# A change to a kernel

A Trainium2 kernel in Tile for eight cores. Each change is traced through the code before it is run; then its result is given, and at the end why.

## The reference

~~~python
import numpy as np
import jax
import jax.numpy as jnp
def _softmax(x, axis=-1):
    return jax.nn.softmax(x, axis=axis)
def _gelu(x):
    return jax.nn.gelu(x, approximate=True)
def _silu(x):
    return jax.nn.silu(x)
def _sigmoid(x):
    return jax.nn.sigmoid(x)
def _layernorm(x, axis=-1, eps=1e-05):
    m = jnp.mean(x, axis=axis, keepdims=True)
    v = jnp.var(x, axis=axis, keepdims=True)
    return (x - m) / jnp.sqrt(v + eps)
def _scatter_add(tgt, idx, src, axis=0):
    return tgt.at[idx].add(src)
def _segment_sum(src, seg, n):
    return jax.ops.segment_sum(src, seg, n)
kernel_name = 'mk_seq_postln_d1_jaxref_r8_97cdf3'
def setup_float32(seed: int=0):
    np.random.seed(seed)
    _w = jnp.asarray
    def _L0_attn_setup():
        import jax, jax.numpy as jnp
        import numpy as np
        D = 128
        B, L = (4, 1024)
        EPS = 1e-06
        key = jax.random.key(0)
        ks = jax.random.split(key, 5)
        scale = 0.02
        X = jax.random.normal(ks[0], (B, L, D), dtype=jnp.float32)
        Wq = jax.random.normal(ks[1], (D, D), dtype=jnp.float32) * scale
        Wk = jax.random.normal(ks[2], (D, D), dtype=jnp.float32) * scale
        Wv = jax.random.normal(ks[3], (D, D), dtype=jnp.float32) * scale
        Wc = jax.random.normal(ks[4], (D, D), dtype=jnp.float32) * scale
        return {'X': X, 'Wq': Wq, 'Wk': Wk, 'Wv': Wv, 'Wc': Wc}
    _L0_attn_in = _L0_attn_setup()
    def _L0_ffn_setup():
        import jax, jax.numpy as jnp
        import numpy as np
        B, S, D, F, E, TOP_K = (4, 256, 128, 512, 8, 2)
        LN_EPS = 1e-05
        key = jax.random.key(0)
        ks = jax.random.split(key, 4)
        sc = lambda fan_in: 1.0 / np.sqrt(fan_in)
        return {'x': jax.random.normal(ks[0], (B, S, D), jnp.float32), 'W1': jax.random.normal(ks[1], (E, D, F), jnp.float32) * sc(D), 'b1': jnp.zeros((E, F), jnp.float32), 'W2': jax.random.normal(ks[2], (E, F, D), jnp.float32) * sc(F), 'b2': jnp.zeros((E, D), jnp.float32), 'Wr': jax.random.normal(ks[3], (D, E), jnp.float32) * sc(D), 'br': jnp.zeros((E,), jnp.float32), 'gamma': jnp.ones((D,), jnp.float32), 'beta': jnp.zeros((D,), jnp.float32)}
    _L0_ffn_in = _L0_ffn_setup()
    _d = {'L0_attn_X': _L0_attn_in['X'], 'L0_attn_Wq': _L0_attn_in['Wq'], 'L0_attn_Wk': _L0_attn_in['Wk'], 'L0_attn_Wv': _L0_attn_in['Wv'], 'L0_attn_Wc': _L0_attn_in['Wc'], 'L0_ffn_W1': _L0_ffn_in['W1'], 'L0_ffn_b1': _L0_ffn_in['b1'], 'L0_ffn_W2': _L0_ffn_in['W2'], 'L0_ffn_b2': _L0_ffn_in['b2'], 'L0_ffn_Wr': _L0_ffn_in['Wr'], 'L0_ffn_br': _L0_ffn_in['br'], 'L0_ffn_gamma': _L0_ffn_in['gamma'], 'L0_ffn_beta': _L0_ffn_in['beta']}
    _x0 = _d['L0_attn_X']
    _d['L0_attn_X'] = jax.random.normal(jax.random.fold_in(jax.random.key(0), 1), (8, 256, 128), dtype=_x0.dtype)
    del _x0
    return _d
def reference_float32(L0_attn_X, L0_attn_Wq, L0_attn_Wk, L0_attn_Wv, L0_attn_Wc, L0_ffn_W1, L0_ffn_b1, L0_ffn_W2, L0_ffn_b2, L0_ffn_Wr, L0_ffn_br, L0_ffn_gamma, L0_ffn_beta):
    def _L0_attn_ref(X, Wq, Wk, Wv, Wc):
        import jax, jax.numpy as jnp
        import numpy as np
        D = 128
        B, L = (4, 1024)
        EPS = 1e-06
        V = jnp.einsum('bld,de->ble', X, Wv)
        K = jnp.exp(jnp.einsum('bld,de->ble', X, Wk))
        K_factor = jnp.cumsum(K, axis=1) + EPS
        S = jnp.cumsum(K * V, axis=1) / K_factor
        Q = jax.nn.sigmoid(jnp.einsum('bld,de->ble', X, Wq))
        O = S * Q
        return jnp.einsum('bld,de->ble', O, Wc)
    def _L0_ffn_ref(x, W1, b1, W2, b2, Wr, br, gamma, beta):
        import jax, jax.numpy as jnp
        import numpy as np
        B, S, D, F, E, TOP_K = (4, 256, 128, 512, 8, 2)
        LN_EPS = 1e-05
        b, s, d = x.shape
        e = Wr.shape[1]
        rw = jax.nn.softmax(x.mean(axis=1) @ Wr + br, axis=-1)
        x_flat = x.reshape(-1, d)
        rw_tok = jnp.repeat(rw, s, axis=0)
        tk_w, tk_i = jax.lax.top_k(rw_tok, TOP_K)
        tk_w = jax.nn.softmax(tk_w, axis=-1)
        h = jax.nn.gelu(jnp.einsum('nd,edf->enf', x_flat, W1) + b1[:, None, :], approximate=False)
        expert_out = jnp.einsum('enf,efd->end', h, W2) + b2[:, None, :]
        onehot = jax.nn.one_hot(tk_i, e, dtype=x.dtype)
        cw = jnp.einsum('nk,nke->ne', tk_w, onehot)
        out = jnp.einsum('ne,end->nd', cw, expert_out).reshape(b, s, d)
        y = out + x
        mu = y.mean(axis=-1, keepdims=True)
        var = y.var(axis=-1, keepdims=True)
        return (y - mu) / jnp.sqrt(var + LN_EPS) * gamma + beta
    x = L0_attn_X
    x = _layernorm(x + _L0_attn_ref(x, L0_attn_Wq, L0_attn_Wk, L0_attn_Wv, L0_attn_Wc), axis=-1)
    x = _layernorm(x + _L0_ffn_ref(x, L0_ffn_W1, L0_ffn_b1, L0_ffn_W2, L0_ffn_b2, L0_ffn_Wr, L0_ffn_br, L0_ffn_gamma, L0_ffn_beta), axis=-1)
    return x
_drawn_inputs = setup_float32
def setup_float32(seed=0):
    import zlib
    import numpy as np
    out = dict(_drawn_inputs(seed))
    spreads = {'L0_ffn_b1': (0.0, 0.341),
     'L0_ffn_b2': (0.0, 0.278),
     'L0_ffn_br': (0.0, 0.1),
     'L0_ffn_gamma': (1.0, 0.2),
     'L0_ffn_beta': (0.0, 0.1)}
    factors = {'L0_attn_Wq': 8.0, 'L0_attn_Wk': 8.0, 'L0_attn_Wv': 8.0, 'L0_attn_Wc': 8.0}
    for name, (base, spread) in spreads.items():
        noise = np.random.default_rng([zlib.crc32(name.encode()), seed]).standard_normal(out[name].shape)
        drawn = base * np.exp(spread * noise) if base else spread * noise
        out[name] = jnp.asarray(drawn.astype(out[name].dtype))
    for name, factor in factors.items():
        out[name] = (out[name] * factor).astype(out[name].dtype)
    return out
def setup_inputs():
    return {k: jnp.asarray(v).astype(jnp.bfloat16) for k, v in setup_float32(0).items()}
def reference(**inputs):
    out = reference_float32(**{k: v.astype(jnp.float32) for k, v in inputs.items()})
    return jax.tree.map(lambda v: v.astype(jnp.bfloat16), out)
~~~

## The kernel

This version passes the check below.

~~~python
from concourse import bass, mybir
from concourse.libnrt import (
    PhysicalAddress,
    get_dma_mask_from_physical,
    logical_to_physical_core_id,
)
AF = mybir.ActivationFunctionType
OP = mybir.AluOpType
F32 = mybir.dt.float32
BF = mybir.dt.bfloat16
U32 = mybir.dt.uint32
ET = mybir.EngineType
def input_shard_spec():
    return {"L0_attn_X": (("core_a", "core_b", "hbm"), None, None)}
def kernel(tc, ins, outs):
    nc = tc.nc
    out = outs[0]
    X = ins["L0_attn_X"]
    P = 128
    with (
        tc.sbuf_pool(name="sb", bufs=1) as sb,
        tc.psum_pool(name="ps", bufs=1) as ps,
    ):
        def T(shape, dt, name):
            return sb.tile(shape, dt, name=name, tag=name)
        def PT(shape, dt, name, tag):
            return ps.tile(shape, dt, name=name, tag=tag)
        every = T([P, 2, 4, 2, P], BF, "every")
        mine = T([P, 2, P], BF, "mine")
        ident = T([P, P], BF, "ident")
        cen = T([P, P], BF, "cen")
        ones = T([P, P], BF, "ones")
        ui = T([P, P], BF, "ui")
        us = T([P, P], BF, "us")
        epsln = T([P, 1], F32, "epsln")
        half = T([P, 1], F32, "half")
        x = T([P, 2, P], BF, "x")
        wk = T([P, P], BF, "wk")
        wv = T([P, P], BF, "wv")
        wq = T([P, P], BF, "wq")
        wc = T([P, P], BF, "wc")
        wr = T([P, 8], BF, "wr")
        brz = T([P, 8], BF, "brz")
        b1z = T([P, 256], BF, "b1z")
        b2z = T([P, P], BF, "b2z")
        bez = T([P, P], BF, "bez")
        gam = T([P, P], BF, "gam")
        w1 = T([P, 8 * 512], BF, "w1")
        w1v = w1[:].rearrange("d (e f) -> d e f", e=8)
        w2 = T([P, 8, 2, 256], BF, "w2")
        w2f = w2[:].rearrange("f e g c -> f (e g c)")
        manual = tc.manual_schedule()
        manual.__enter__()
        nc.sync.dma_start(out=x[:], in_=X[0].rearrange("(p j) d -> p j d", j=2))
        nc.sync.dma_start(out=wk[:], in_=ins["L0_attn_Wk"][:, :])
        nc.sync.dma_start(out=wq[:], in_=ins["L0_attn_Wq"][:, :])
        nc.sync.dma_start(out=wv[:], in_=ins["L0_attn_Wv"][:, :])
        nc.scalar.preload_act_table_set("natural_log_exp_and_others")
        for q in range(4):
            e2 = slice(2 * q, 2 * q + 2)
            nc.sync.dma_start(out=w1v[:, e2], in_=ins["L0_ffn_W1"][e2].rearrange("e d f -> d e f"))
        for q in range(4):
            e2 = slice(2 * q, 2 * q + 2)
            nc.sync.dma_start(out=w2[:, e2],
                              in_=ins["L0_ffn_W2"][e2].rearrange("e (g f b) d -> f e g (b d)", b=2, g=2))
        nc.vector.memset(ident[:], 0.0)
        nc.vector.memset(ones[:], 1.0)
        nc.vector.memset(epsln[:], 1e-5)
        nc.vector.memset(half[:], 0.5)
        for t in (brz, b1z, b2z, bez):
            nc.vector.memset(t[:], 0.0)
        nc.gpsimd.dma_start(out=wc[:], in_=ins["L0_attn_Wc"][:, :])
        nc.gpsimd.affine_select(out=ident[:], in_=ident[:], pattern=[[-1, P]],
                                compare_op=OP.not_equal, fill=1.0, base=0, channel_multiplier=1)
        nc.gpsimd.dma_start(out=wr[:], in_=ins["L0_ffn_Wr"][:, :])
        nc.gpsimd.affine_select(out=ui[:], in_=ones[:], pattern=[[1, P]],
                                compare_op=OP.is_ge, fill=0.0, base=0, channel_multiplier=-1)
        nc.gpsimd.affine_select(out=us[:], in_=ones[:], pattern=[[1, P]],
                                compare_op=OP.is_gt, fill=0.0, base=0, channel_multiplier=-1)
        nc.gpsimd.dma_start(out=b1z[0:16, :], in_=ins["L0_ffn_b1"].rearrange("e (g f) -> (e g) f", g=2))
        nc.gpsimd.dma_start(out=brz[0:1, :], in_=ins["L0_ffn_br"][:].unsqueeze(0))
        nc.gpsimd.dma_start(out=bez[0:1, :], in_=ins["L0_ffn_beta"][:].unsqueeze(0))
        nc.gpsimd.dma_start(out=gam[:], in_=ins["L0_ffn_gamma"][:].unsqueeze(0).to_broadcast([P, P]))
        nc.gpsimd.dma_start(out=b2z[0:8, :], in_=ins["L0_ffn_b2"][:, :])
        xtp = [PT([P, P], BF, f"xtp{j}", ("b0", "b3")[j]) for j in range(2)]
        xT = T([P, 2, P], BF, "xT")
        for j in range(2):
            nc.tensor.transpose(xtp[j][:], x[:, j], ident[:])
        for j in range(2):
            nc.vector.tensor_copy(xT[:, j], xtp[j][:])
        nc.vector.tensor_scalar(cen[:], ident[:], -1.0 / P, None, OP.add)
        kp = [PT([P, P], F32, f"kp{j}", ("b1", "b4")[j]) for j in range(2)]
        for j in range(2):
            nc.tensor.matmul(kp[j][:], xT[:, j], wk[:], start=True, stop=True)
        qp = PT([P, 2, P], F32, "qp", "b2")
        nc.tensor.matmul(qp[:], wq[:], xT[:], start=True, stop=True)
        vp = PT([P, 2, P], F32, "vp", "b7")
        for j in range(2):
            nc.tensor.matmul(vp[:, j], xT[:, j], wv[:], start=True, stop=True)
        K = T([P, 2, P], BF, "K")
        for j in range(2):
            nc.scalar.activation(K[:, j], kp[j][:], AF.Exp)
        eq = T([P, 2, P], F32, "eq")
        nc.scalar.activation(eq[:], qp[:], AF.Exp, scale=-1.0)
        wneg = T([P, P], F32, "wneg")
        wm = T([P, 1], F32, "wm")
        nc.scalar.activation(wneg[:], wc[:], AF.Copy, scale=-(2.0 ** -47), accum_out=wm[:])
        wcs = T([P, P], BF, "wcs")
        nc.scalar.activation(wcs[:], wc[:], AF.Identity, scale=2.0 ** -40, bias=wm[:])
        e1 = T([P, 2, P], F32, "e1")
        nc.vector.tensor_scalar(e1[:], eq[:], 2.0 ** 40, 1.0, OP.min, OP.add)
        KV = T([P, 2, P], BF, "KV")
        nc.vector.tensor_tensor(KV[:, 0], K[:, 0], vp[:, 0], OP.mult)
        cd = [PT([P, P], F32, f"cd{j}", ("b3", "b1")[j]) for j in range(2)]
        cn = [PT([P, P], F32, f"cn{j}", ("b5", "b6")[j]) for j in range(2)]
        z = [PT([P, P], F32, f"z{j}", ("b0", "b4")[j]) for j in range(2)]
        def cums(dst, src):
            nc.tensor.matmul(dst[0][:], src[:, 0], ui[:], start=True, stop=False)
            nc.tensor.matmul(dst[0][:], src[:, 1], us[:], start=False, stop=True)
            nc.tensor.matmul(dst[1][:], src[:, 0], ui[:], start=True, stop=False)
            nc.tensor.matmul(dst[1][:], src[:, 1], ui[:], start=False, stop=True)
        cums(cd, K)
        for j in range(2):
            nc.tensor.matmul(z[j][:], xT[:, j], cen[:], start=True, stop=False)
        wT = PT([P, P], BF, "wT", "b2")
        nc.tensor.transpose(wT[:], wcs[:], ident[:])
        den = T([P, 2, P], F32, "den")
        lnd = T([P, 2, P], F32, "lnd")
        rden = T([P, 2, P], F32, "rden")
        O = T([P, 2, P], BF, "O")
        for j in range(2):
            nc.vector.scalar_tensor_tensor(den[:, j], cd[j][:], 1e-6, e1[:, j], OP.add, OP.mult)
        for j in range(2):
            nc.scalar.activation(lnd[:, j], den[:, j], AF.Ln, scale=2.0 ** -40)
        for j in range(2):
            nc.scalar.activation(rden[:, j], lnd[:, j], AF.Exp, scale=-1.0)
        nc.vector.tensor_tensor(KV[:, 1], K[:, 1], vp[:, 1], OP.mult)
        cums(cn, KV)
        fl = PT([P, P], F32, "fl", "b7")
        def fill(n):
            for _ in range(n):
                nc.tensor.matmul(fl[:], ones[:], ident[:], start=True, stop=True)
        wTs = T([P, P], BF, "wTs")
        nc.vector.tensor_copy(wTs[:], wT[:])
        ab = PT([P, 2, 8], F32, "ab", "b3")
        nc.tensor.matmul(ab[:, 0], cen[:], wr[:], start=True, stop=True)
        nc.tensor.matmul(ab[:, 1], wTs[:], wr[:], start=True, stop=True)
        abh = T([P, 2, 8], BF, "abh")
        abl = T([P, 2, 8], BF, "abl")
        nc.vector.tensor_copy(abh[:], ab[:])
        fill(5)
        for j in range(2):
            nc.vector.tensor_tensor(O[:, j], rden[:, j], cn[j][:], OP.mult)
            nc.tensor.matmul(z[j][:], O[:, j], wcs[:], start=False, stop=True)
        nc.vector.tensor_tensor(abl[:], ab[:], abh[:], OP.subtract)
        zw = PT([P, 2, 8], F32, "zw", "b1")
        for j in range(2):
            nc.tensor.matmul(zw[:, j], xT[:, j], abh[:, 0], start=True, stop=False)
            nc.tensor.matmul(zw[:, j], xT[:, j], abl[:, 0], start=False, stop=False)
            nc.tensor.matmul(zw[:, j], O[:, j], abh[:, 1], start=False, stop=False)
            nc.tensor.matmul(zw[:, j], O[:, j], abl[:, 1], start=False, stop=True)
        zws = T([P, 2, 8], F32, "zws")
        nc.scalar.activation(zws[:], zw[:], AF.Copy, scale=1.0 / 256)
        st = T([P, 2, 6], F32, "st")
        mv = T([P, 2, 2], F32, "mv")
        lv = T([P, 2], F32, "lv")
        rs = T([P, 2], F32, "rs")
        x1 = T([P, 2, P], BF, "x1")
        for j in range(2):
            nc.vector.bn_stats(st[:, j], z[j][:])
        for j in range(2):
            nc.vector.bn_aggr(mv[:, j], st[:, j])
        nc.scalar.activation(lv[:], mv[:, :, 1], AF.Ln, bias=epsln[:])
        nc.scalar.activation(rs[:], lv[:], AF.Exp, scale=-0.5)
        nc.scalar.preload_act_table_set("gelu_and_others")
        for j in range(2):
            nc.vector.tensor_scalar(x1[:, j], z[j][:], rs[:, j:j + 1], None, OP.mult)
        lg = PT([P, 8], F32, "lg", "b2")
        nc.tensor.matmul(lg[:], ones[:], brz[:], start=True, stop=False)
        fill(7)
        for j in range(2):
            nc.tensor.matmul(lg[:], rs[:, j:j + 1].to_broadcast([P, P]), zws[:, j], start=False, stop=(j == 1))
        fill(2)
        x1p = PT([P, 2, P], BF, "x1p", "b3")
        x1T = T([P, 256], BF, "x1T")
        for j in range(2):
            nc.tensor.transpose(x1p[:, j], x1[:, j], ident[:])
        fill(6)
        mx = T([P, 8], F32, "mx")
        nc.vector.max(mx[:], lg[:])
        ix = T([P, 8], U32, "ix")
        nc.vector.max_index(ix[:], mx[:], lg[:])
        dl = T([P, 8], F32, "dl")
        nc.vector.tensor_scalar(dl[:], mx[:], mx[:, 0:1], 0.5, OP.subtract, OP.mult)
        nc.vector.tensor_copy(x1T[:].rearrange("d (j s q) -> d s j q", j=2, s=2),
                              x1p[:].rearrange("d s (q j) -> d s j q", j=2))
        y = [PT([P, P], F32, f"y{j}", ("b5", "b6")[j]) for j in range(2)]
        xa = PT([P, 2, P], F32, "xa", "b7")
        for j in range(2):
            nc.tensor.matmul(y[j][:], x1T[:, j * P:(j + 1) * P], ident[:], start=True, stop=False)
        why = "max_index over eight values gives 0..7"
        def reg(k, eng):
            return nc.values_load(ix[0:1, k:k + 1], engines=[eng], min_val=0, max_val=7,
                                  skip_runtime_bounds_check_because=why)
        th = T([P, 8], F32, "th")
        nc.scalar.activation(th[:], dl[:], AF.Tanh)
        w1s = T([P, 2, 512], BF, "w1s")
        eg = [reg(k, ET.Pool) for k in range(2)]
        for k in range(2):
            nc.gpsimd.tensor_copy(w1s[:, k], w1[:, bass.ds(eg[k] * 512, 512)])
        ev = [reg(0, ET.DVE), None]
        omt = T([P, 8], F32, "omt")
        nc.vector.tensor_scalar(omt[:], th[:], -1.0, 1.0, OP.mult, OP.add)
        rom = T([P, 8], F32, "rom")
        nc.vector.reciprocal(rom[:], omt[:])
        ex = T([P, 8], F32, "ex")
        sume = T([P, 1], F32, "sume")
        nc.vector.scalar_tensor_tensor(ex[:], th[:], 1.0, rom[:], OP.add, OP.mult, accum_out=sume[:])
        rsum = T([P, 1], F32, "rsum")
        nc.vector.reciprocal(rsum[:], sume[:])
        dp = T([P, 1], F32, "dp")
        nc.vector.scalar_tensor_tensor(dp[:], ex[:, 0:1], ex[:, 1:2], rsum[:], OP.subtract, OP.mult)
        ev[1] = reg(1, ET.DVE)
        hp = {}
        h = {}
        def hidden(j, k, ep):
            c = 2 * j + k
            hp[c] = PT([P, 2, 2, P], F32, f"hp{c}", ("b0", "b4", "b2", "b3")[c])
            h[c] = T([P, 2, 2, P], BF, f"h{c}")
            pick = ident[:, bass.ds(ep * 2, 2)].unsqueeze(2).to_broadcast([P, 2, P])
            for b in range(2):
                nc.tensor.matmul(hp[c][:, :, b], b1z[:].rearrange("r (f b) -> r f b", b=2)[:, :, b], pick,
                                 start=(b == 0), stop=False)
            for i in range(4):
                if j == 0:
                    cols = w1[:].rearrange("d (c b) -> d c b", b=2)[:, bass.ds(ep * 256 + (i // 2) * P, P), i % 2]
                else:
                    cols = w1s[:, k, (i // 2) * 256:(i // 2 + 1) * 256].rearrange("d (f b) -> d f b", b=2)[:, :, i % 2]
                nc.tensor.matmul(hp[c][:, i // 2, i % 2], cols, x1T[:, j * P:(j + 1) * P], start=False, stop=(i == 3))
        def gelu(c):
            nc.scalar.activation(h[c][:], hp[c][:], AF.Gelu)
        w2s = T([P, 2, 512], BF, "w2s")
        def outp(j, k):
            c = 2 * j + k
            for i in range(4):
                nc.tensor.matmul(y[j][:], h[c][:, i // 2, i % 2], w2s[:, k, i * P:(i + 1) * P], start=False,
                                 stop=(k == 1 and i == 3))
        cw = T([P, 1], BF, "cw")
        def outb(j):
            nc.tensor.matmul(y[j][:], cw[:].to_broadcast([P, P]), b2z[:], start=False, stop=False)
        ep = [None, None]
        ep[0] = reg(0, ET.PE)
        hidden(0, 0, ep[0])
        ep[1] = reg(1, ET.PE)
        hidden(0, 1, ep[1])
        gelu(0)
        tw = T([P, 1], F32, "tw")
        nc.scalar.activation(tw[:], dp[:], AF.Tanh, scale=0.5)
        w01 = T([P, 2], F32, "w01")
        nc.vector.tensor_scalar(w01[:, 0:1], tw[:], 0.5, 0.5, OP.mult, OP.add)
        nc.vector.tensor_scalar(w01[:, 1:2], tw[:], -0.5, 0.5, OP.mult, OP.add)
        for k in range(2):
            nc.vector.tensor_scalar(w2s[:, k], w2f[:, bass.ds(ev[k] * 512, 512)], w01[:, k:k + 1], None, OP.mult)
        cwa = T([P, 2], F32, "cwa")
        for k in range(2):
            nc.gpsimd.tensor_tensor(cwa[:, k:k + 1], ident[:, bass.ds(eg[k], 1)], w01[:, k:k + 1], OP.mult)
        nc.gpsimd.tensor_tensor(cw[:], cwa[:, 0:1], cwa[:, 1:2], OP.add)
        gelu(1)
        hidden(1, 0, ep[0])
        gelu(2)
        for j in range(2):
            nc.tensor.matmul(xa[:, j], x1T[:, j * P:(j + 1) * P], ident[:], start=True, stop=False)
            nc.tensor.matmul(xa[:, j], ones[:], bez[:], start=False, stop=True)
        hidden(1, 1, ep[1])
        gelu(3)
        outp(0, 0)
        outb(0)
        outp(0, 1)
        outp(1, 0)
        outb(1)
        outp(1, 1)
        nc.scalar.preload_act_table_set("sqrt_and_others")
        st2 = T([P, 2, 6], F32, "st2")
        mv2 = T([P, 2, 2], F32, "mv2")
        s2 = T([P, 2], F32, "s2")
        es2 = T([P, 2], F32, "es2")
        g = T([P, 2, P], F32, "g")
        v = T([P, 2, P], F32, "v")
        st3 = T([P, 2, 6], F32, "st3")
        mv3 = T([P, 2, 2], F32, "mv3")
        r3 = T([P, 2], F32, "r3")
        t2 = T([P, 2], F32, "t2")
        s3 = T([P, 2], F32, "s3")
        def c(j):
            return slice(j, j + 1)
        def stat_y(j):
            nc.vector.bn_stats(st2[:, j], y[j][:])
            nc.vector.bn_aggr(mv2[:, j], st2[:, j])
            if j == 0:
                nc.vector.tensor_scalar(t2[:, c(j)], mv2[:, j, 1:2], 1e-5, None, OP.add)
                nc.gpsimd.tensor_tensor(s2[:, c(j)], t2[:, c(j)], half[:], OP.pow)
            else:
                nc.scalar.activation(s2[:, c(j)], mv2[:, j, 1:2], AF.Sqrt, bias=epsln[:])
        def make_g(j):
            nc.vector.scalar_tensor_tensor(g[:, j], y[j][:], mv2[:, j, 0:1], gam[:], OP.subtract, OP.mult)
            nc.vector.tensor_scalar(es2[:, c(j)], mv2[:, j, 1:2], 1e-5, 1e-5, OP.add, OP.mult)
        def make_v(j):
            nc.vector.scalar_tensor_tensor(v[:, j], xa[:, j], s2[:, c(j)], g[:, j], OP.mult, OP.add)
        def finish(j):
            nc.vector.reciprocal(r3[:, c(j)], s3[:, c(j)])
            nc.vector.tensor_scalar(mine[:, j], v[:, j], mv3[:, j, 0:1], r3[:, c(j)], OP.subtract, OP.mult)
        def root3(j):
            nc.scalar.activation(s3[:, c(j)], mv3[:, j, 1:2], AF.Sqrt, bias=es2[:, c(j)])
        stat_y(0)
        make_g(0)
        stat_y(1)
        make_v(0)
        make_g(1)
        nc.vector.bn_stats(st3[:, 0], v[:, 0])
        make_v(1)
        nc.vector.bn_aggr(mv3[:, 0], st3[:, 0])
        root3(0)
        nc.vector.bn_stats(st3[:, 1], v[:, 1])
        nc.vector.bn_aggr(mv3[:, 1], st3[:, 1])
        root3(1)
        finish(0)
        finish(1)
        manual.__exit__(None, None, None)
        o = out.rearrange("(m h) (q j s) d -> (h q) j m (s d)", h=2, j=2, s=2)
        with tc.collective(replica_groups=[list(range(8))], shared_outs=[every[:]], sems=4) as cc:
            for j in range(2):
                for arm in tc.SwitchCoreId([ET.Pool] if j == 0 else [ET.Pool, ET.SP], n=512):
                    rank = arm.logical % 8
                    root = logical_to_physical_core_id(arm.logical - rank, arm.node_id_4, trn_type="TRN2")
                    pa = PhysicalAddress.from_phys(root, node_id=arm.node_id_4)
                    mask = get_dma_mask_from_physical(arm.pa.phys, root)
                    far = rank // 4
                    hq = slice(64 * (rank % 2), 64 * (rank % 2) + 64)
                    for t in range(2):
                        cc.remote_dma(every[hq, j, rank // 2, t], mine[64 * t:64 * t + 64, j],
                                      remote_sem=cc.sems[2 * j + far],
                                      pid=pa.pnc, routing_id=pa.rid, dma_engine_mask=mask)
                    if rank == 0 and j == 1:
                        for jj, far in ((0, 0), (0, 1), (1, 0), (1, 1)):
                            total = sum(
                                get_dma_mask_from_physical(
                                    logical_to_physical_core_id(arm.logical + r, arm.node_id_4, trn_type="TRN2"), root
                                ).bit_count()
                                for r in range(4 * far, 4 * far + 4)
                            )
                            m2 = slice(2 * far, 2 * far + 2)
                            part = every[:, jj, m2]
                            cc.wait_inc(cc.sems[2 * jj + far], 2 * total, acquire=[part])
                            nc.sync.dma_start(out=o[:, jj, m2], in_=part.rearrange("q r s d -> q r (s d)"))
~~~

## The check

Each version is built for the chip and then run in the instruction-level simulator with its race detector on. The run must end, and the outputs must be finite and agree with the reference within bounds. A version can fail by a data race, a semaphore race, a deadlock, NaN or inf, wrong values, a read of memory that it has not written, or a refusal by the build. The simulator fills memory that was never written with NaN and refuses most reads of bytes that still belong to an earlier tile. Tile gives a tile its slot at its first write; tiles of one tag take their slots in the order in which the code first writes them, while other ready work may be reordered; a deadlock over slots is found when the kernel is built. The race detector takes semaphore waits and drains, with what follows from them, as order. Queue order serves between TensorE's matmuls and transposes, except in the row-tile case below; on another engine it does not order a compute instruction's write after an earlier compute instruction's read, whatever the distance. It also counts as data races, when nothing orders them, two engines on one PSUM bank and 32-partition quadrant, reads included; two matmuls from different row tiles of one tiling mode into one bank and quadrant; and two Pool instructions in which different Q7 cores both read or both write the same 16 partitions, the cores being counted from each operand's start partition. A wait on an engine's compute instruction covers its earlier compute instructions. Most reads of SBUF or PSUM bytes last written under another tensor's name are refused, padding included.

## Change 1, to the kernel above

~~~diff
--- before.py
+++ after.py
@@ -51,37 +51,43 @@
         w2f = w2[:].rearrange("f e g c -> f (e g c)")
         manual = tc.manual_schedule()
         manual.__enter__()
+        nc.vector.memset(ident[:], 0.0)
+        nc.vector.memset(ones[:], 1.0)
+        for t in (brz, b1z, b2z, bez):
+            nc.vector.memset(t[:], 0.0)
         nc.sync.dma_start(out=x[:], in_=X[0].rearrange("(p j) d -> p j d", j=2))
         nc.sync.dma_start(out=wk[:], in_=ins["L0_attn_Wk"][:, :])
         nc.sync.dma_start(out=wq[:], in_=ins["L0_attn_Wq"][:, :])
         nc.sync.dma_start(out=wv[:], in_=ins["L0_attn_Wv"][:, :])
         nc.scalar.preload_act_table_set("natural_log_exp_and_others")
-        for q in range(4):
+        nc.sync.dma_start(out=wc[:], in_=ins["L0_attn_Wc"][:, :])
+        def load_w1(q):
             e2 = slice(2 * q, 2 * q + 2)
             nc.sync.dma_start(out=w1v[:, e2], in_=ins["L0_ffn_W1"][e2].rearrange("e d f -> d e f"))
-        for q in range(4):
+        def load_w2(q):
             e2 = slice(2 * q, 2 * q + 2)
             nc.sync.dma_start(out=w2[:, e2],
                               in_=ins["L0_ffn_W2"][e2].rearrange("e (g f b) d -> f e g (b d)", b=2, g=2))
-        nc.vector.memset(ident[:], 0.0)
-        nc.vector.memset(ones[:], 1.0)
+        load_w1(0)
+        nc.sync.dma_start(out=wr[:], in_=ins["L0_ffn_Wr"][:, :])
+        load_w1(1)
+        nc.sync.dma_start(out=brz[0:1, :], in_=ins["L0_ffn_br"][:].unsqueeze(0))
+        load_w1(2)
+        nc.sync.dma_start(out=b1z[0:16, :], in_=ins["L0_ffn_b1"].rearrange("e (g f) -> (e g) f", g=2))
+        load_w1(3)
+        nc.sync.dma_start(out=bez[0:1, :], in_=ins["L0_ffn_beta"][:].unsqueeze(0))
+        for q in range(4):
+            load_w2(q)
+        nc.sync.dma_start(out=b2z[0:8, :], in_=ins["L0_ffn_b2"][:, :])
+        nc.sync.dma_start(out=gam[:], in_=ins["L0_ffn_gamma"][:].unsqueeze(0).to_broadcast([P, P]))
         nc.vector.memset(epsln[:], 1e-5)
         nc.vector.memset(half[:], 0.5)
-        for t in (brz, b1z, b2z, bez):
-            nc.vector.memset(t[:], 0.0)
-        nc.gpsimd.dma_start(out=wc[:], in_=ins["L0_attn_Wc"][:, :])
         nc.gpsimd.affine_select(out=ident[:], in_=ident[:], pattern=[[-1, P]],
                                 compare_op=OP.not_equal, fill=1.0, base=0, channel_multiplier=1)
-        nc.gpsimd.dma_start(out=wr[:], in_=ins["L0_ffn_Wr"][:, :])
         nc.gpsimd.affine_select(out=ui[:], in_=ones[:], pattern=[[1, P]],
                                 compare_op=OP.is_ge, fill=0.0, base=0, channel_multiplier=-1)
         nc.gpsimd.affine_select(out=us[:], in_=ones[:], pattern=[[1, P]],
                                 compare_op=OP.is_gt, fill=0.0, base=0, channel_multiplier=-1)
-        nc.gpsimd.dma_start(out=b1z[0:16, :], in_=ins["L0_ffn_b1"].rearrange("e (g f) -> (e g) f", g=2))
-        nc.gpsimd.dma_start(out=brz[0:1, :], in_=ins["L0_ffn_br"][:].unsqueeze(0))
-        nc.gpsimd.dma_start(out=bez[0:1, :], in_=ins["L0_ffn_beta"][:].unsqueeze(0))
-        nc.gpsimd.dma_start(out=gam[:], in_=ins["L0_ffn_gamma"][:].unsqueeze(0).to_broadcast([P, P]))
-        nc.gpsimd.dma_start(out=b2z[0:8, :], in_=ins["L0_ffn_b2"][:, :])
         xtp = [PT([P, P], BF, f"xtp{j}", ("b0", "b3")[j]) for j in range(2)]
         xT = T([P, 2, P], BF, "xT")
         for j in range(2):
@@ -112,8 +118,11 @@
         KV = T([P, 2, P], BF, "KV")
         nc.vector.tensor_tensor(KV[:, 0], K[:, 0], vp[:, 0], OP.mult)
         cd = [PT([P, P], F32, f"cd{j}", ("b3", "b1")[j]) for j in range(2)]
-        cn = [PT([P, P], F32, f"cn{j}", ("b5", "b6")[j]) for j in range(2)]
         z = [PT([P, P], F32, f"z{j}", ("b0", "b4")[j]) for j in range(2)]
+        fl = [PT([P, P], F32, "fl0", "b6")]
+        def fill(n):
+            for _ in range(n):
+                nc.tensor.matmul(fl[0][:], ones[:], ident[:], start=True, stop=True)
         def cums(dst, src):
             nc.tensor.matmul(dst[0][:], src[:, 0], ui[:], start=True, stop=False)
             nc.tensor.matmul(dst[0][:], src[:, 1], us[:], start=False, stop=True)
@@ -123,7 +132,9 @@
         for j in range(2):
             nc.tensor.matmul(z[j][:], xT[:, j], cen[:], start=True, stop=False)
         wT = PT([P, P], BF, "wT", "b2")
+        fill(3)
         nc.tensor.transpose(wT[:], wcs[:], ident[:])
+        fill(3)
         den = T([P, 2, P], F32, "den")
         lnd = T([P, 2, P], F32, "lnd")
         rden = T([P, 2, P], F32, "rden")
@@ -135,11 +146,9 @@
         for j in range(2):
             nc.scalar.activation(rden[:, j], lnd[:, j], AF.Exp, scale=-1.0)
         nc.vector.tensor_tensor(KV[:, 1], K[:, 1], vp[:, 1], OP.mult)
+        cn = [PT([P, P], F32, f"cn{j}", ("b5", "b6")[j]) for j in range(2)]
         cums(cn, KV)
-        fl = PT([P, P], F32, "fl", "b7")
-        def fill(n):
-            for _ in range(n):
-                nc.tensor.matmul(fl[:], ones[:], ident[:], start=True, stop=True)
+        fl[0] = PT([P, P], F32, "fl1", "b7")
         wTs = T([P, P], BF, "wTs")
         nc.vector.tensor_copy(wTs[:], wT[:])
         ab = PT([P, 2, 8], F32, "ab", "b3")
@@ -147,12 +156,13 @@
         nc.tensor.matmul(ab[:, 1], wTs[:], wr[:], start=True, stop=True)
         abh = T([P, 2, 8], BF, "abh")
         abl = T([P, 2, 8], BF, "abl")
-        nc.vector.tensor_copy(abh[:], ab[:])
-        fill(5)
+        fill(2)
         for j in range(2):
             nc.vector.tensor_tensor(O[:, j], rden[:, j], cn[j][:], OP.mult)
             nc.tensor.matmul(z[j][:], O[:, j], wcs[:], start=False, stop=True)
+        nc.vector.tensor_copy(abh[:], ab[:])
         nc.vector.tensor_tensor(abl[:], ab[:], abh[:], OP.subtract)
+        fill(1)
         zw = PT([P, 2, 8], F32, "zw", "b1")
         for j in range(2):
             nc.tensor.matmul(zw[:, j], xT[:, j], abh[:, 0], start=True, stop=False)
@@ -177,14 +187,15 @@
             nc.vector.tensor_scalar(x1[:, j], z[j][:], rs[:, j:j + 1], None, OP.mult)
         lg = PT([P, 8], F32, "lg", "b2")
         nc.tensor.matmul(lg[:], ones[:], brz[:], start=True, stop=False)
-        fill(7)
+        fill(5)
         for j in range(2):
             nc.tensor.matmul(lg[:], rs[:, j:j + 1].to_broadcast([P, P]), zws[:, j], start=False, stop=(j == 1))
         fill(2)
-        x1p = PT([P, 2, P], BF, "x1p", "b3")
+        x1p = PT([P, 2, 2, 64], F32, "x1p", "b3")
         x1T = T([P, 256], BF, "x1T")
         for j in range(2):
-            nc.tensor.transpose(x1p[:, j], x1[:, j], ident[:])
+            nc.tensor.matmul(x1p[:, :, j], x1[:, j], ident[:].rearrange("p (q j) -> p j q", j=2),
+                             start=(j == 0), stop=(j == 1))
         fill(6)
         mx = T([P, 8], F32, "mx")
         nc.vector.max(mx[:], lg[:])
@@ -192,8 +203,7 @@
         nc.vector.max_index(ix[:], mx[:], lg[:])
         dl = T([P, 8], F32, "dl")
         nc.vector.tensor_scalar(dl[:], mx[:], mx[:, 0:1], 0.5, OP.subtract, OP.mult)
-        nc.vector.tensor_copy(x1T[:].rearrange("d (j s q) -> d s j q", j=2, s=2),
-                              x1p[:].rearrange("d s (q j) -> d s j q", j=2))
+        nc.vector.tensor_copy(x1T[:], x1p[:].rearrange("d j s q -> d (j s q)"))
         y = [PT([P, P], F32, f"y{j}", ("b5", "b6")[j]) for j in range(2)]
         xa = PT([P, 2, P], F32, "xa", "b7")
         for j in range(2):
@@ -303,7 +313,7 @@
                 nc.scalar.activation(s2[:, c(j)], mv2[:, j, 1:2], AF.Sqrt, bias=epsln[:])
         def make_g(j):
             nc.vector.scalar_tensor_tensor(g[:, j], y[j][:], mv2[:, j, 0:1], gam[:], OP.subtract, OP.mult)
-            nc.vector.tensor_scalar(es2[:, c(j)], mv2[:, j, 1:2], 1e-5, 1e-5, OP.add, OP.mult)
+            nc.gpsimd.tensor_scalar(es2[:, c(j)], mv2[:, j, 1:2], 1e-5, 1e-5, OP.add, OP.mult)
         def make_v(j):
             nc.vector.scalar_tensor_tensor(v[:, j], xa[:, j], s2[:, c(j)], g[:, j], OP.mult, OP.add)
         def finish(j):
@@ -311,6 +321,7 @@
             nc.vector.tensor_scalar(mine[:, j], v[:, j], mv3[:, j, 0:1], r3[:, c(j)], OP.subtract, OP.mult)
         def root3(j):
             nc.scalar.activation(s3[:, c(j)], mv3[:, j, 1:2], AF.Sqrt, bias=es2[:, c(j)])
+        nb = T([P, 1], F32, "nb")
         stat_y(0)
         make_g(0)
         stat_y(1)
@@ -321,34 +332,35 @@
         nc.vector.bn_aggr(mv3[:, 0], st3[:, 0])
         root3(0)
         nc.vector.bn_stats(st3[:, 1], v[:, 1])
+        nc.vector.reciprocal(r3[:, 0:1], s3[:, 0:1])
+        nc.gpsimd.tensor_scalar(nb[:], mv3[:, 0, 0:1], r3[:, 0:1], -1.0, OP.mult, OP.mult)
         nc.vector.bn_aggr(mv3[:, 1], st3[:, 1])
         root3(1)
-        finish(0)
+        nc.scalar.activation(mine[:, 0], v[:, 0], AF.Identity, scale=r3[:, 0:1], bias=nb[:])
         finish(1)
         manual.__exit__(None, None, None)
         o = out.rearrange("(m h) (q j s) d -> (h q) j m (s d)", h=2, j=2, s=2)
         with tc.collective(replica_groups=[list(range(8))], shared_outs=[every[:]], sems=4) as cc:
-            for j in range(2):
-                for arm in tc.SwitchCoreId([ET.Pool] if j == 0 else [ET.Pool, ET.SP], n=512):
-                    rank = arm.logical % 8
-                    root = logical_to_physical_core_id(arm.logical - rank, arm.node_id_4, trn_type="TRN2")
-                    pa = PhysicalAddress.from_phys(root, node_id=arm.node_id_4)
-                    mask = get_dma_mask_from_physical(arm.pa.phys, root)
-                    far = rank // 4
-                    hq = slice(64 * (rank % 2), 64 * (rank % 2) + 64)
+            for arm in tc.SwitchCoreId([ET.Pool, ET.SP], n=512):
+                rank = arm.logical % 8
+                root = logical_to_physical_core_id(arm.logical - rank, arm.node_id_4, trn_type="TRN2")
+                pa = PhysicalAddress.from_phys(root, node_id=arm.node_id_4)
+                mask = get_dma_mask_from_physical(arm.pa.phys, root)
+                hq = slice(64 * (rank % 2), 64 * (rank % 2) + 64)
+                for j in range(2):
                     for t in range(2):
                         cc.remote_dma(every[hq, j, rank // 2, t], mine[64 * t:64 * t + 64, j],
-                                      remote_sem=cc.sems[2 * j + far],
+                                      remote_sem=cc.sems[2 * j + rank // 4],
                                       pid=pa.pnc, routing_id=pa.rid, dma_engine_mask=mask)
-                    if rank == 0 and j == 1:
-                        for jj, far in ((0, 0), (0, 1), (1, 0), (1, 1)):
+                if rank == 0:
+                    for j in range(2):
+                        for far in range(2):
                             total = sum(
                                 get_dma_mask_from_physical(
                                     logical_to_physical_core_id(arm.logical + r, arm.node_id_4, trn_type="TRN2"), root
                                 ).bit_count()
                                 for r in range(4 * far, 4 * far + 4)
                             )
-                            m2 = slice(2 * far, 2 * far + 2)
-                            part = every[:, jj, m2]
-                            cc.wait_inc(cc.sems[2 * jj + far], 2 * total, acquire=[part])
-                            nc.sync.dma_start(out=o[:, jj, m2], in_=part.rearrange("q r s d -> q r (s d)"))
+                            part = every[:, j, 2 * far:2 * far + 2]
+                            cc.wait_inc(cc.sems[2 * j + far], 2 * total, acquire=[part])
+                            nc.sync.dma_start(out=o[:, j, 2 * far:2 * far + 2], in_=part.rearrange("q r s d -> q r (s d)"))
~~~

### Trace

1. The diff, in its order.
 - Loads: memsets of `ident`, `ones`, `brz`, `b1z`, `b2z`, `bez` move to the front. `wc`, `wr`, `brz`, `b1z`, `bez`, `b2z`, `gam` go from the Pool queue to SP, between `load_w1(q)` and `load_w2(q)`.
 - `fl` becomes a list: `fl0` in tag b6, later `fl1` in b7. `fill(3)` stands before and after the transpose into `wT`. `cn` is created later.
 - The `abh` copy moves behind the two `O` products. Fill counts change.
 - `x1p` becomes F32 `[P,2,2,64]` in b3, written by two matmuls and copied contiguously into `x1T`.
 - `es2` moves to Pool. A new `nb` is computed on Pool. `mine[:, 0]` is written by ScalarE.
 - The two core switches merge into one over Pool and SP, with `j` inside.

2. Loads. Do the moved DMAs need something that only the Pool queue gives? The Trainium skill's DMA page ties casts and accumulates to GpSimd. All inputs are bfloat16 and every destination here is `BF`, so no cast occurs. `gam` reads a repeated source row, which that page permits, and its destination names each element once. Trip q=0 fills experts 0-1, q=3 experts 6-7; `load_w2` covers the same four pairs. The coverage is unchanged.

3. Does a zeroing memset land after its load? `b1z[0:16]`, `brz[0:1]`, `bez[0:1]` and `b2z[0:8]` are loaded after `nc.vector.memset(t[:], 0.0)` in the text, so each DMA carries a write-after-write dependency on the memset and Tile makes that wait. `ones` and `ident` are set before the three `affine_select` lines, `epsln` and `half` well before `lv` and `stat_y`. `wc` is loaded before `wneg`, `wr` before `ab`. None is read unwritten.

4. Tag order. b6 now sees `fl0` (first written by the first `fill(3)`), `cn1` (in `cums(cn, KV)`), then `y1`. The last line to touch `fl0` is the second `fill(3)`, which stands before `cums(cn, KV)`, so it can be released before `cn1`. Its accessors and `cn1`'s first writer are all TensorE, in program order. b7 sees `vp`, `fl1`, `xa`: the last read of `vp` is the `KV[:, 1]` product, which stands before `cums(cn, KV)` and so before `fill(2)`. The last `fill(6)` precedes the matmuls into `xa`. No cycle of slots appears.

5. Could `fl0` spoil `cn1`? `cums` writes `dst[1]` first with `start=True` over all 128 columns and partitions. That clears the bits and overwrites, so the fill's ones do not survive. `fl0` and `fl1` are never read.

6. The moved `abh`. VectorE order is `wTs`, `O0`, `O1`, `abh`, `abl`. TensorE order is the two `ab` matmuls, `fill(2)`, two `z` matmuls, `fill(1)`, `zw`. `O` needs `rden` and `cn`; `z` needs `O`; `abh` needs `ab`, issued earlier; `zw` needs `abh` and `abl`. Every arrow points back in the text. `abl` takes one PSUM input, `ab`, and one from SBUF.

7. `x1p`. Can the second matmul destroy or add to the first? j=0 writes `x1p[:, :, 0]`, columns 0-63 and 128-191, with `start=True`. j=1 writes columns 64-127 and 192-255 with `start=False`. The tile is 2*2*64*4 = 1024 bytes, one bank. The skill's PSUM page says that a first matmul clears the bits of the whole bank on its quadrants and that a strided output sets only the columns it addresses; so j=1 finds clear bits and overwrites. Old data of `ab` is not added.

8. Values of that transpose. Output at d, j', q is the sum over p of `x1[p, s, d]` times `ident[p, 2q+j']`, which is `x1[2q+j', s, d]`. For j'=1, q=63 that is token row 127. The old copy took column 2q+j of `x1p[:, s]` into position (j, s, q). The new flat order `(j s q)` is the same 256 columns. A product by 1.0 summed with zeros in FP32 returns the bfloat16 value exactly. Shapes agree: moving operand `[P,2,64]`, output `[P,2,64]`, copy `[P,256]`.

9. Pool operands. `es2` reads `mv2` and writes `es2`, both SBUF F32; `nb` reads `mv3` and `r3`, SBUF F32. No PSUM operand reaches Pool. Every Pool compute operand starts at partition 0 across 128 partitions, so each Q7 core meets only its own 16. `es2[:, j]` is written in `make_g(j)`, before `root3(j)` uses it as bias.

10. The tail. VectorE: `bn_stats` of `v[:, 1]`, reciprocal of `s3[:, 0]`, `bn_aggr` of `mv3[:, 1]`, then `finish(1)`. ScalarE: `root3(0)`, `root3(1)`, then `mine[:, 0]`. Might the reciprocal and `root3(1)` wait on each other? The reciprocal needs only `root3(0)`, whose inputs `mv3[:, 0]` and `es2[:, 0]` precede it; `root3(1)` then follows `bn_aggr`. There is no loop. `nb` is minus mean times r3, so Identity with scale r3 and bias `nb` gives (v - mean) * r3. Identity is a cheap filler function that the skill puts in every set. `finish(0)` is gone, but `r3[:, 0]` and `mine[:, 0]` each still have one writer. ScalarE's write of `mine[:, 0]` and VectorE's of `mine[:, 1]` are disjoint.

11. Collective. Each rank sends j=0 and j=1, t=0 and 1, to semaphore `2 * j + rank // 4`. Rank 0 uses 0 and 2; rank 7 uses 1 and 3, `every` rows 64-127, index 3. Each semaphore receives two DMAs from each of four ranks, each counted by its mask, matching `2 * total`. Waits are met as (0,0), (0,1), (1,0), (1,1), the old order. Rank 0 sends all four of its own DMAs before waiting, so no wait depends on a later send. `mine` is complete in text before the switch, and each `part` is acquired before its output DMA.

12. The riskiest new access is the second write into `x1p` without `start`; `start=(j == 0)` on the first, with disjoint columns, closes it. Next comes ScalarE as a new writer of `mine[:, 0]`, which Tile's tracking covers. No step leaves a fault, so the forecast is that the version passes, with some doubt left for the merged switch.

Verdict before the run: it passes the check (chance of passing: 86 in 100).

### Result

The version passed the check.

## Why change 1 passed

A near version gave wrong values:

~~~text
AssertionError: relative error 1.881557e-01 > 2e-2
assert 0.18815573075062877 < 0.02
~~~

From that version to this one:

~~~diff
--- before.py
+++ after.py
@@ -52,4 +52,8 @@
         manual = tc.manual_schedule()
         manual.__enter__()
+        nc.vector.memset(ident[:], 0.0)
+        nc.vector.memset(ones[:], 1.0)
+        for t in (brz, b1z, b2z, bez):
+            nc.vector.memset(t[:], 0.0)
         nc.sync.dma_start(out=x[:], in_=X[0].rearrange("(p j) d -> p j d", j=2))
         nc.sync.dma_start(out=wk[:], in_=ins["L0_attn_Wk"][:, :])
@@ -77,10 +81,6 @@
         nc.sync.dma_start(out=b2z[0:8, :], in_=ins["L0_ffn_b2"][:, :])
         nc.sync.dma_start(out=gam[:], in_=ins["L0_ffn_gamma"][:].unsqueeze(0).to_broadcast([P, P]))
-        nc.vector.memset(ident[:], 0.0)
-        nc.vector.memset(ones[:], 1.0)
         nc.vector.memset(epsln[:], 1e-5)
         nc.vector.memset(half[:], 0.5)
-        for t in (brz, b1z, b2z, bez):
-            nc.vector.memset(t[:], 0.0)
         nc.gpsimd.affine_select(out=ident[:], in_=ident[:], pattern=[[-1, P]],
                                 compare_op=OP.not_equal, fill=1.0, base=0, channel_multiplier=1)
@@ -192,8 +192,9 @@
             nc.tensor.matmul(lg[:], rs[:, j:j + 1].to_broadcast([P, P]), zws[:, j], start=False, stop=(j == 1))
         fill(2)
-        x1p = PT([P, 2, P], BF, "x1p", "b3")
+        x1p = PT([P, 2, 2, 64], F32, "x1p", "b3")
         x1T = T([P, 256], BF, "x1T")
         for j in range(2):
-            nc.tensor.transpose(x1p[:, j], x1[:, j], ident[:])
+            nc.tensor.matmul(x1p[:, :, j], x1[:, j], ident[:].rearrange("p (q j) -> p j q", j=2),
+                             start=(j == 0), stop=(j == 1))
         fill(6)
         mx = T([P, 8], F32, "mx")
@@ -203,6 +204,5 @@
         dl = T([P, 8], F32, "dl")
         nc.vector.tensor_scalar(dl[:], mx[:], mx[:, 0:1], 0.5, OP.subtract, OP.mult)
-        nc.vector.tensor_copy(x1T[:].rearrange("d (j s q) -> d s q j", j=2, s=2),
-                              x1p[:].rearrange("d s (q j) -> d s q j", j=2))
+        nc.vector.tensor_copy(x1T[:], x1p[:].rearrange("d j s q -> d (j s q)"))
         y = [PT([P, P], F32, f"y{j}", ("b5", "b6")[j]) for j in range(2)]
         xa = PT([P, 2, P], F32, "xa", "b7")
~~~

The pass hangs on the order in the text of the zeroing memsets and the bias loads. In this version `for t in (brz, b1z, b2z, bez):` with `nc.vector.memset(t[:], 0.0)` stands before every `nc.sync.dma_start`. The loads `brz[0:1, :]`, `b1z[0:16, :]`, `bez[0:1, :]` and `b2z[0:8, :]` therefore come second, and the write-after-write dependency that Tile tracks keeps them second. The zeros remain only in the rows that no load fills.

The near version has the same loads on SP, but its memsets follow all of them, after the `gam` load. The same tracking then faithfully puts the zeros last: `br`, `b1`, `beta` and `b2` are all erased. The inputs draw these with spreads 0.1, 0.341, 0.1 and 0.278, so finite but wrong outputs follow, as in `relative error 1.881557e-01 > 2e-2`. No race need appear, since the wrong order is an enforced one.

The rest of the near diff very likely bears no blame. Both forms of the `x1p` copy put column `(q j)` of half `s` at `(j s q)` of `x1T`. In the earlier passing kernel the memsets also stood after the SP loads, but the bias loads were `nc.gpsimd.dma_start` lines further down, so they still came last. The rule is that Tile tracks write-after-write and keeps it in the order of the code.

On a chip. No chip run of this version is shown, and a pass in the simulator leaves that open.

The trace in hindsight. The forecast was right. Step 3 decided it: it asks "Does a zeroing memset land after its load?" and closes that with the text order, which is exactly where the near version failed.

Step 1 is false in "between `load_w1(q)` and `load_w2(q)`". Of the seven moved loads, four (`wr`, `brz`, `b1z`, `bez`) stand there; `wc` comes before `load_w1(0)`, and `b2z` and `gam` come after the last `load_w2(q)`. The verdict does not rest on it. Step 8 is also wrong to call the row for j'=1, q=63 "token row 127": it is row 127 of the tile, which by the load of `x` holds tokens 254 and 255; the equality of the two copies stands.

Step 12 named the `x1p` write as the riskiest access; the near run points to the memset order instead. The pass settles, for the simulator, the doubt about "the merged switch".

To carry over. When loads into part of a zero-filled tile are moved to another queue and higher in the code, check that the zeroing memset still precedes each load in the text, because Tile enforces the written order of two writes even when it erases the data.
